# A change to a kernel

A Trainium2 kernel in raw Bass. Each change is traced through the code before it is run; then its result is given, and at the end why.

## The inputs

From the reference program:

~~~python
kernel_name = 'mk_dlrm_tower_d1_rec_r8_547c8e'
~~~

The reference program's inputs, by name, type and shape:

~~~text
r_bottom_output: float32 [512, 128]
ids: int32 [512, 26]
tbl_0: float32 [125000, 128]
tbl_1: float32 [1000, 128]
tbl_2: float32 [1000, 128]
tbl_3: float32 [12500, 128]
tbl_4: float32 [1000, 128]
tbl_5: float32 [12500, 128]
tbl_6: float32 [12500, 128]
tbl_7: float32 [12500, 128]
tbl_8: float32 [1250, 128]
tbl_9: float32 [12500, 128]
tbl_10: float32 [12500, 128]
tbl_11: float32 [12500, 128]
tbl_12: float32 [1250, 128]
tbl_13: float32 [1250, 128]
tbl_14: float32 [12500, 128]
tbl_15: float32 [1250, 128]
tbl_16: float32 [1000, 128]
tbl_17: float32 [1000, 128]
tbl_18: float32 [1000, 128]
tbl_19: float32 [1250, 128]
tbl_20: float32 [1000, 128]
tbl_21: float32 [1000, 128]
tbl_22: float32 [1250, 128]
tbl_23: float32 [1250, 128]
tbl_24: float32 [1000, 128]
tbl_25: float32 [1000, 128]
W_top1: float32 [479, 512]
b_top1: float32 [512]
W_top2: float32 [512, 256]
b_top2: float32 [256]
W_top3: float32 [256, 1]
~~~

## The kernel

This version passes the check below.

~~~python
from contextlib import ExitStack
import concourse.bass as bass
from concourse import mybir
F32 = mybir.dt.float32
F32R = mybir.dt.float32r
I32 = mybir.dt.int32
ALU = mybir.AluOpType
ACT = mybir.ActivationFunctionType
B = 512
D = 128
TABLES = 26
NF = TABLES + 1
LANES = 128
TILES = B // LANES
Q = 4
QP = 32
U = LANES // Q
LOOKED_UP = [1, 2, 4, 16, 17, 18, 20, 21]
GATHERED = [i for i in range(TABLES) if i not in LOOKED_UP]
SLOTS = [0] + [i + 1 for i in GATHERED] + [i + 1 for i in LOOKED_UP]
NG = len(GATHERED)
NL = len(LOOKED_UP)
TURNED = NG + 1
GROUP = 4
GROUPS = [range(a, min(a + GROUP, TURNED)) for a in range(0, TURNED, GROUP)]
ROWS = 1000
KP = 125
KC = ROWS // KP
HALF = KC // 2
DELTAS = NF // 2
ZG = 9
ZC = NF // ZG
ZK = ZG * DELTAS
H1, H2 = 512, 256
M1, M2 = H1 // 128, H2 // 128
GM = (Q - 1) * QP + NF
UNIT = 8
UNITS = U // UNIT
BANKS = 4
WARM_UP = 14
OH_RING, HL_RING, RAW_RING = 3, 2, 3
def work_order():
    turns = [("turn", t, g) for t in range(TILES) for g in range(len(GROUPS))]
    order = []
    for j in range(NL):
        order.append(("look", j, 0))
        if j:
            order.append(turns.pop(0))
    order.append(turns.pop(0))
    for t in range(TILES):
        while len(turns) > 1 and turns[1][1] <= t:
            order.append(turns.pop(0))
        if t >= 2:
            order += [("l2", t - 2, 0), ("l3", t - 2, 0), ("pairs", t - 1, 0)]
        if turns and turns[0][1] <= t:
            order.append(turns.pop(0))
        order.append(("gram", t, 0))
        if t == 0:
            while turns[0][1] == 1:
                order.append(turns.pop(0))
        if t == 1:
            order.append(("pairs", t - 1, 0))
        order.append(("gram", t, 1))
        if t >= 1:
            order.append(("l1", t - 1, 0))
    t = TILES - 1
    return order + [("pairs", t, 0), ("l2", t - 1, 0), ("l1", t, 0), ("l3", t - 1, 0), ("l2", t, 0), ("l3", t, 0)]
ORDER = work_order()
BANKS_OF = {"look": [0], "pairs": [0], "l1": [0, 1], "l2": [0, 1], "l3": [0], "gram": []}
USES = [(step, i, p) for step, i, part in ORDER for p in BANKS_OF.get(step, [part])]
def bank(step, i, part=0):
    return USES.index((step, i, part)) % BANKS
def tower(nc, bottom, ids, ids_t, tables, w1, b1, w2, b2, w3, out):
    ctx = ExitStack()
    with ctx:
        def sb(name, shape, dt=F32):
            return ctx.enter_context(nc.sbuf_tensor(name, shape, dt))
        def sem(name):
            return ctx.enter_context(nc.semaphore(name))
        ids_sb = sb("ids_sb", [128, TILES * TABLES], I32)
        bot = sb("bot", [128, TILES, D])
        rows = sb("rows", [128, TILES, NG, D])
        emb = sb("emb", [128, TILES, LANES, QP])
        gram = sb("gram", [128, 2, NF, U])
        pairs = sb("pairs", [128, NF - 1 + DELTAS, QP])
        z = sb("z", [128, NF * DELTAS])
        zt = sb("zt", [ZK, 2, ZC, LANES])
        h1 = sb("h1", [128, 2, M1, LANES])
        h2 = sb("h2", [128, 2, M2, LANES])
        y = sb("y", [1, B])
        raw = sb("raw", [KP, RAW_RING, KC * D])
        hi = sb("hi", [KP, HL_RING, KC * D], F32R)
        lo = sb("lo", [KP, HL_RING, KC * D], F32R)
        ids_b = sb("ids_b", [KP, HL_RING, B], I32)
        ids_f = sb("ids_f", [KP, HL_RING, B])
        onehot = sb("onehot", [KP, OH_RING, HALF, B], F32R)
        first_i = sb("first_i", [KP, 1], I32)
        first_f = sb("first_f", [KP, 1])
        ident = sb("ident", [128, 128])
        w1z = sb("w1z", [ZK, ZC, H1])
        w1b = sb("w1b", [128, H1])
        w2_sb = sb("w2_sb", [128, M1, H2])
        w3_sb = sb("w3_sb", [128, M2])
        b1_sb = sb("b1_sb", [128, M1])
        b2_sb = sb("b2_sb", [128, M2])
        ring = ctx.enter_context(nc.psum_tensor("ring", [128, BANKS, 512], F32))
        gps = ctx.enter_context(nc.psum_tensor("gps", [128, 2, UNIT, 128], F32))
        ids_in = sem("ids_in")
        bot_in = sem("bot_in")
        w_in = sem("w_in")
        raw_in = [sem(f"raw_in{k}") for k in range(RAW_RING)]
        idb_in = [sem(f"idb_in{j}") for j in range(NL)]
        rows_in = [[sem(f"rows_in{t}_{g}") for g in range(len(GROUPS))] for t in range(TILES)]
        out_done = sem("out_done")
        ident_set = sem("ident_set")
        blank_set = sem("blank_set")
        ones_set = sem("ones_set")
        pad_set = sem("pad_set")
        row_set = sem("row_set")
        row_ready = sem("row_ready")
        idf_ready = sem("idf_ready")
        hi_ready = sem("hi_ready")
        lo_ready = sem("lo_ready")
        oh_ready = sem("oh_ready")
        oh_used = sem("oh_used")
        turned = sem("turned")
        emb_look = sem("emb_look")
        emb_turned = sem("emb_turned")
        gram_done = sem("gram_done")
        cut_act = sem("cut_act")
        cut_dve = sem("cut_dve")
        pairs_ready = sem("pairs_ready")
        z_ready = sem("z_ready")
        pairs_done = sem("pairs_done")
        zt_ready = sem("zt_ready")
        l1_done = sem("l1_done")
        h1_act = sem("h1_act")
        h1_dve = sem("h1_dve")
        l2_done = sem("l2_done")
        h2_act = sem("h2_act")
        h2_dve = sem("h2_dve")
        l3_done = sem("l3_done")
        y_ready = sem("y_ready")
        def emb_slots(t, first, count):
            return emb[:, t, :, first:first + count].rearrange("d p f -> d f p")
        block = ctx.enter_context(nc.Block())
        @block.sync
        def _(sp):
            sp.dma_start(ids_sb[:], ids.rearrange("(p t) f -> p (t f)", t=TILES)).then_inc(ids_in, 16)
            def load_ids(j):
                if j >= HL_RING:
                    sp.wait_ge(idf_ready, j - HL_RING + 1)
                row = ids_t[LOOKED_UP[j]:LOOKED_UP[j] + 1, :]
                sp.dma_start(ids_b[:, j % HL_RING, :], row.broadcast_to([KP, B])).then_inc(idb_in[j], 16)
            for j in range(NL):
                load_ids(j)
                if j >= RAW_RING:
                    sp.wait_ge(lo_ready, j - RAW_RING + 1)
                sp.dma_start(raw[:, j % RAW_RING, :], tables[LOOKED_UP[j]].rearrange("(p k) d -> p (k d)", k=KC)
                             ).then_inc(raw_in[j % RAW_RING], 16)
                if j == RAW_RING - 1:
                    sp.dma_start(bot[:], bottom.rearrange("(p t) d -> p t d", t=TILES)).then_inc(bot_in, 16)
                    sp.dma_start(w1z[:], w1[0:ZC * ZK, :].rearrange("(c k) n -> k c n", c=ZC)).then_inc(w_in, 16)
                    sp.dma_start(w1b[:], w1[ZC * ZK:, :]).then_inc(w_in, 16)
                    sp.dma_start(w2_sb[:], w2.rearrange("(c k) n -> k c n", c=M1)).then_inc(w_in, 16)
                    sp.dma_start(w3_sb[:], w3).then_inc(w_in, 16)
                    sp.dma_start(b1_sb[:], b1).then_inc(w_in, 16)
                    sp.dma_start(b2_sb[:], b2).then_inc(w_in, 16)
            sp.wait_ge(y_ready, TILES)
            sp.dma_start(out.rearrange("b o -> o b"), y[:]).then_inc(out_done, 16)
            sp.wait_ge(out_done, 16)
        @block.gpsimd
        def _(pool):
            nc.gpsimd.iota(first_i[:], pattern=[[1, 1]], base=0, channel_multiplier=-KC).then_inc(row_set, 1)
            pool.wait_ge(ones_set, 1)
            nc.gpsimd.affine_select(out=ident[:], in_=ident[:], compare_op=ALU.is_equal, fill=0.0, base=0,
                                    pattern=[[-1, 128]], channel_multiplier=1).then_inc(ident_set, 1)
            pool.wait_ge(ids_in, 16)
            def gather(t, g):
                for slot in GROUPS[g]:
                    if slot == 0:
                        continue
                    table = GATHERED[slot - 1]
                    col = t * TABLES + table
                    nc.gpsimd.indirect_dma_start(
                        out=rows[:, t, slot - 1, :], out_offset=None, in_=tables[table],
                        in_offset=bass.IndirectOffsetOnAxis(ap=ids_sb[:, col:col + 1], axis=0),
                    ).then_inc(rows_in[t][g], 16)
            for t in range(TILES):
                for g in range(len(GROUPS)):
                    gather(t, g)
        @block.scalar
        def _(act):
            def float_ids(j):
                act.wait_ge(idb_in[j], 16)
                if j >= HL_RING:
                    act.wait_ge(oh_ready, 2 * (j - HL_RING + 1))
                if j == 0:
                    act.wait_ge(row_ready, 1)
                nc.scalar.activation(ids_f[:, j % HL_RING, :], ids_b[:, j % HL_RING, :], ACT.Identity,
                                     bias=first_f[:]).then_inc(idf_ready, 1)
            def split(j):
                act.wait_ge(raw_in[j % RAW_RING], 16 * (j // RAW_RING + 1))
                if j >= HL_RING:
                    act.wait_ge(oh_used, 2 * (j - HL_RING + 1))
                nc.scalar.copy(hi[:, j % HL_RING, :], raw[:, j % RAW_RING, :]).then_inc(hi_ready, 1)
            for step, t, part in ORDER:
                if step == "look":
                    if t == 0:
                        for j in range(HL_RING):
                            float_ids(j)
                            split(j)
                    elif t + 1 < NL:
                        float_ids(t + 1)
                        split(t + 1)
                    act.wait_ge(oh_used, 2 * (t + 1))
                    b = bank(step, t)
                    slot = TURNED + t
                    nc.scalar.copy(emb[:, :, :, slot], ring[:, b, :].rearrange("d (p t) -> d t p", t=TILES)
                                   ).then_inc(emb_look, 1)
                elif step == "turn":
                    act.wait_ge(turned, t * len(GROUPS) + part + 1)
                    b = bank(step, t, part)
                    slots = GROUPS[part]
                    n = len(slots)
                    nc.scalar.copy(emb_slots(t, slots[0], n),
                                   ring[:, b, 0:n * LANES].rearrange("d (f p) -> d f p", f=n)
                                   ).then_inc(emb_turned, 1)
                elif step == "gram":
                    if t == 0:
                        act.wait_ge(blank_set, 1)
                    if t >= 2:
                        act.wait_ge(pairs_ready, 2 * (t - 1))
                    for n in range(part * UNITS // 2, (part + 1) * UNITS // 2):
                        act.wait_ge(gram_done, t * UNITS + n + 1)
                        for q in (2, 3):
                            ins = nc.scalar.copy(
                                gram[QP * q:min(QP * q + QP, GM), t % 2, :, UNIT * n:UNIT * n + UNIT].rearrange("g f u -> g u f"),
                                gps[QP * q:min(QP * q + QP, GM), n % 2, :, NF * q:NF * q + NF])
                        ins.then_inc(cut_act, 1)
                elif step == "pairs":
                    if t >= 2:
                        act.wait_ge(l1_done, 2 * (t - 1))
                    act.wait_ge(pairs_done, t + 1)
                    b = bank(step, t)
                    nc.scalar.copy(zt[:, t % 2, :, :], ring[0:ZK, b, 0:ZC * LANES].rearrange("k (c p) -> k c p", c=ZC)
                                   ).then_inc(zt_ready, 1)
                elif step == "l1":
                    if t == 0:
                        act.wait_ge(w_in, 16 * 6)
                    if t >= 2:
                        act.wait_ge(l2_done, M2 * (t - 1))
                    b = bank(step, t, 0)
                    act.wait_ge(l1_done, 2 * t + 1)
                    for m in range(M1 // 2):
                        nc.scalar.activation(h1[:, t % 2, m, :], ring[:, b, m * LANES:(m + 1) * LANES], ACT.Relu,
                                             bias=b1_sb[:, m:m + 1]).then_inc(h1_act, 1)
                elif step == "l2":
                    if t >= 2:
                        act.wait_ge(l3_done, t - 1)
                    b = bank(step, t)
                    act.wait_ge(l2_done, M2 * t + 1)
                    nc.scalar.activation(h2[:, t % 2, 0, :], ring[:, b, 0:LANES], ACT.Relu,
                                         bias=b2_sb[:, 0:1]).then_inc(h2_act, 1)
                elif step == "l3":
                    b = bank(step, t)
                    act.wait_ge(l3_done, t + 1)
                    nc.scalar.copy(y[0:1, :].rearrange("o (u q t) -> o q u t", q=Q, t=TILES)[:, :, :, t],
                                   ring[0:1, b, 0:LANES].rearrange("o (q u) -> o q u", q=Q)
                                   ).then_inc(y_ready, 1)
        @block.vector
        def _(dve):
            nc.vector.memset(ident[:], 1.0).then_inc(ones_set, 1)
            dve.wait_ge(row_set, 1)
            nc.vector.tensor_copy(first_f[:], first_i[:]).then_inc(row_ready, 1)
            nc.vector.memset(emb[:, :, :, NF:QP], 0.0).then_inc(pad_set, 1)
            nc.vector.memset(gram[QP * (Q - 1):, :, :, :], 0.0).then_inc(blank_set, 1)
            for step, t, part in ORDER:
                if step == "look":
                    dve.wait_ge(idf_ready, t + 1)
                    for half in range(2):
                        n = 2 * t + half
                        if n >= OH_RING:
                            dve.wait_ge(oh_used, n - OH_RING + 1)
                        for k in range(HALF):
                            chunk = HALF * half + k
                            ins = nc.vector.tensor_scalar(onehot[:, n % OH_RING, k, :], ids_f[:, t % HL_RING, :],
                                                          float(chunk), None, ALU.is_equal)
                        ins.then_inc(oh_ready, 1)
                        if half == 0:
                            dve.wait_ge(hi_ready, t + 1)
                            if t >= HL_RING:
                                dve.wait_ge(oh_used, 2 * (t - HL_RING + 1))
                            nc.vector.tensor_tensor(lo[:, t % HL_RING, :], raw[:, t % RAW_RING, :],
                                                    hi[:, t % HL_RING, :].bitcast(F32),
                                                    ALU.subtract).then_inc(lo_ready, 1)
                elif step == "gram":
                    if t >= 2:
                        dve.wait_ge(pairs_ready, 2 * (t - 1))
                    for n in range(part * UNITS // 2, (part + 1) * UNITS // 2):
                        dve.wait_ge(gram_done, t * UNITS + n + 1)
                        for q in (0, 1):
                            ins = nc.vector.tensor_copy(
                                gram[QP * q:QP * q + QP, t % 2, :, UNIT * n:UNIT * n + UNIT].rearrange("g f u -> g u f"),
                                gps[QP * q:QP * q + QP, n % 2, :, NF * q:NF * q + NF])
                        ins.then_inc(cut_dve, 1)
                    if part == 0:
                        continue
                    dve.wait_ge(cut_dve, UNITS * (t + 1))
                    dve.wait_ge(cut_act, UNITS * (t + 1))
                    if t:
                        dve.wait_ge(z_ready, t)
                    nc.vector.transpose(pairs[:, 0:NF - 1, :], gram[:, t % 2, 1:NF, :]).then_inc(pairs_ready, 1)
                    nc.vector.transpose(pairs[:, NF - 1:, :], gram[:, t % 2, 0:DELTAS, :]).then_inc(pairs_ready, 1)
                    dve.wait_ge(pairs_ready, 2 * (t + 1))
                    if t:
                        dve.wait_ge(pairs_done, t)
                    start = pairs[:, 0, 0:1]
                    picked = bass.AP(start.tensor, start.offset, [list(start.ap[0]), [QP + 1, NF], [QP, DELTAS]])
                    nc.vector.tensor_copy(z[:].rearrange("p (g e) -> p g e", g=NF), picked).then_inc(z_ready, 1)
                elif step == "l1":
                    if t == 0:
                        dve.wait_ge(w_in, 16 * 6)
                    if t >= 2:
                        dve.wait_ge(l2_done, M2 * (t - 1))
                    b = bank(step, t, 1)
                    dve.wait_ge(l1_done, 2 * t + 2)
                    for n in range(M1 // 2):
                        m = M1 // 2 + n
                        nc.vector.tensor_scalar(h1[:, t % 2, m, :], ring[:, b, n * LANES:(n + 1) * LANES],
                                                b1_sb[:, m:m + 1], 0.0, ALU.add, ALU.max).then_inc(h1_dve, 1)
                elif step == "l2":
                    if t >= 2:
                        dve.wait_ge(l3_done, t - 1)
                    b = bank(step, t, 1)
                    dve.wait_ge(l2_done, M2 * t + 2)
                    nc.vector.tensor_scalar(h2[:, t % 2, 1, :], ring[:, b, 0:LANES],
                                            b2_sb[:, 1:2], 0.0, ALU.add, ALU.max).then_inc(h2_dve, 1)
        @block.tensor
        def _(pe):
            def wait_emptied(step, t, part=0):
                n = USES.index((step, t, part))
                if n < BANKS:
                    return
                was, i, g = USES[n - BANKS]
                if was == "look":
                    pe.wait_ge(emb_look, i + 1)
                elif was == "turn":
                    pe.wait_ge(emb_turned, i * len(GROUPS) + g + 1)
                elif was == "pairs":
                    pe.wait_ge(zt_ready, i + 1)
                elif was == "l1":
                    pe.wait_ge(h1_dve if g else h1_act, M1 // 2 * (i + 1))
                elif was == "l2":
                    pe.wait_ge(h2_dve if g else h2_act, i + 1)
                elif was == "l3":
                    pe.wait_ge(y_ready, i + 1)
            pe.wait_ge(ident_set, 1)
            for n in range(WARM_UP):
                nc.tensor.matmul(gps[:, 0, 0, :], ident[:], ident[:], start=True, stop=True)
            for step, t, part in ORDER:
                b = bank(step, t, part) if step != "gram" else None
                if step == "look":
                    wait_emptied(step, t)
                    pe.wait_ge(hi_ready, t + 1)
                    for half in range(2):
                        n = 2 * t + half
                        pe.wait_ge(oh_ready, n + 1)
                        for part_of in (hi, lo):
                            if part_of is lo and half == 0:
                                pe.wait_ge(lo_ready, t + 1)
                            for k in range(HALF):
                                chunk = HALF * half + k
                                mm = nc.tensor.matmul(ring[:, b, :],
                                                      part_of[:, t % HL_RING, chunk * D:(chunk + 1) * D],
                                                      onehot[:, n % OH_RING, k, :],
                                                      start=(chunk == 0 and part_of is hi),
                                                      stop=(chunk == KC - 1 and part_of is lo))
                        mm.then_inc(oh_used, 1)
                elif step == "turn":
                    if (t, part) == (0, 0):
                        pe.wait_ge(bot_in, 16)
                    slots = GROUPS[part]
                    wait_emptied(step, t, part)
                    pe.wait_ge(rows_in[t][part], 16 * sum(s > 0 for s in slots))
                    for n, slot in enumerate(slots):
                        src = rows[:, t, slot - 1, :] if slot else bot[:, t, :]
                        mm = nc.tensor.transpose(ring[:, b, n * LANES:(n + 1) * LANES], src, ident[:])
                    mm.then_inc(turned, 1)
                elif step == "gram":
                    if t == 0:
                        pe.wait_ge(emb_look, NL)
                        pe.wait_ge(pad_set, 1)
                    pe.wait_ge(emb_turned, (t + 1) * len(GROUPS))
                    for n in range(part * UNITS // 2, (part + 1) * UNITS // 2):
                        unit = t * UNITS + n
                        if unit >= 2:
                            pe.wait_ge(cut_act, unit - 1)
                            pe.wait_ge(cut_dve, unit - 1)
                        for k in range(UNIT):
                            four = emb[:, t, Q * (UNIT * n + k):Q * (UNIT * n + k + 1), :]
                            mm = nc.tensor.matmul(gps[0:GM, n % 2, k, 0:Q * NF], four.rearrange("d q f -> d (q f)")[:, 0:GM],
                                                  four[:, :, 0:NF], start=True, stop=True)
                        mm.then_inc(gram_done, 1)
                elif step == "pairs":
                    wait_emptied(step, t)
                    pe.wait_ge(z_ready, t + 1)
                    for c in range(ZC):
                        mm = nc.tensor.transpose(ring[0:ZK, b, c * LANES:(c + 1) * LANES],
                                                 z[:, c * ZK:(c + 1) * ZK], ident[:])
                    mm.then_inc(pairs_done, 1)
                elif step == "l1":
                    if t == 0:
                        pe.wait_ge(w_in, 16 * 6)
                    pe.wait_ge(zt_ready, t + 1)
                    for m in range(M1):
                        half, n = divmod(m, M1 // 2)
                        if n == 0:
                            wait_emptied(step, t, half)
                        o = ring[:, bank(step, t, half), n * LANES:(n + 1) * LANES]
                        nc.tensor.matmul(o, w1b[:, m * 128:(m + 1) * 128], emb[:, t, :, 0].rearrange("d (u q) -> d q u", q=Q),
                                         start=True, stop=False)
                        for c in range(ZC):
                            mm = nc.tensor.matmul(o, w1z[:, c, m * 128:(m + 1) * 128], zt[:, t % 2, c, :],
                                                  start=False, stop=(c == ZC - 1))
                        if n:
                            mm.then_inc(l1_done, 1)
                elif step == "l2":
                    for m in range(M2):
                        wait_emptied(step, t, m)
                        o = ring[:, bank(step, t, m), 0:LANES]
                        for k in range(M1):
                            half, n = divmod(k, M1 // 2)
                            if m == 0:
                                pe.wait_ge(h1_dve if half else h1_act, M1 // 2 * t + n + 1)
                            mm = nc.tensor.matmul(o, w2_sb[:, k, m * 128:(m + 1) * 128], h1[:, t % 2, k, :],
                                                  start=(k == 0), stop=(k == M1 - 1))
                        mm.then_inc(l2_done, 1)
                elif step == "l3":
                    wait_emptied(step, t)
                    for k in range(M2):
                        pe.wait_ge(h2_dve if k % 2 else h2_act, t + 1)
                        mm = nc.tensor.matmul(ring[0:1, b, 0:LANES], w3_sb[:, k:k + 1], h2[:, t % 2, k, :],
                                              start=(k == 0), stop=(k == M2 - 1))
                    mm.then_inc(l3_done, 1)
def pair_rows():
    rows = []
    for g in range(NF):
        for delta in range(1, DELTAS + 1):
            i, j = sorted((SLOTS[g], SLOTS[(g + delta) % NF]))
            rows.append(i * (2 * NF - i - 1) // 2 + j - i - 1)
    return rows
def kernel(**inputs):
    import numpy as np
    import concourse.bacc as bacc
    from concourse.bass_utils import run_bass_kernel_spmd
    nc = bacc.Bacc("TRN2", target_bir_lowering=False, num_devices=1)
    arrays = {}
    def given(name, array):
        array = np.ascontiguousarray(array)
        arrays[name] = array
        return nc.dram_tensor(name, array.shape, mybir.dt.from_np(array.dtype), kind="ExternalInput").ap()
    w1 = np.asarray(inputs["W_top1"])
    order = pair_rows() + list(range(NF * DELTAS, w1.shape[0]))
    ids = np.asarray(inputs["ids"])
    bottom_d = given("bottom", inputs["r_bottom_output"])
    ids_d = given("ids", ids)
    ids_t_d = given("ids_t", ids.T)
    tables_d = [given(f"tbl_{i}", inputs[f"tbl_{i}"]) for i in range(TABLES)]
    w1_d = given("w1", w1[order])
    b1_d = given("b1", np.asarray(inputs["b_top1"]).reshape(M1, 128).T)
    w2_d = given("w2", inputs["W_top2"])
    b2_d = given("b2", np.asarray(inputs["b_top2"]).reshape(M2, 128).T)
    w3_d = given("w3", np.asarray(inputs["W_top3"]).reshape(M2, 128).T)
    out_d = nc.dram_tensor("out", (B, 1), F32, kind="ExternalOutput").ap()
    tower(nc, bottom_d, ids_d, ids_t_d, tables_d, w1_d, b1_d, w2_d, b2_d, w3_d, out_d)
    return run_bass_kernel_spmd(nc, [arrays], core_ids=[0]).results[0]["out"]
~~~

## The check

Each version is built for the chip and then run in the instruction-level simulator with its race detector on. The run must end, and the outputs must be finite and agree with the reference within bounds. A version can fail by a data race, a semaphore race, a deadlock, NaN or inf, wrong values, a read of memory that it has not written, or a refusal by the build. The simulator fills memory that was never written with NaN and refuses most reads of bytes that still belong to an earlier tile.

## Change 1, to the kernel above

~~~diff
--- before.py
+++ after.py
@@ -47,17 +47,22 @@
         if j:
             order.append(turns.pop(0))
     order.append(turns.pop(0))
+    def turn(t, leave):
+        while turns and turns[0][1] <= t and sum(x[1] <= t for x in turns) > leave:
+            order.append(turns.pop(0))
     for t in range(TILES):
-        while len(turns) > 1 and turns[1][1] <= t:
-            order.append(turns.pop(0))
+        turn(t, 2)
         if t >= 2:
-            order += [("l2", t - 2, 0), ("l3", t - 2, 0), ("pairs", t - 1, 0)]
-        if turns and turns[0][1] <= t:
-            order.append(turns.pop(0))
+            order.append(("l2", t - 2, 0))
+        turn(t, 1)
+        if t >= 2:
+            order.append(("l3", t - 2, 0))
+        turn(t, 0)
+        if t >= 2:
+            order.append(("pairs", t - 1, 0))
         order.append(("gram", t, 0))
         if t == 0:
-            while turns[0][1] == 1:
-                order.append(turns.pop(0))
+            turn(1, 0)
         if t == 1:
             order.append(("pairs", t - 1, 0))
         order.append(("gram", t, 1))
@@ -172,6 +177,7 @@
         @block.gpsimd
         def _(pool):
             nc.gpsimd.iota(first_i[:], pattern=[[1, 1]], base=0, channel_multiplier=-KC).then_inc(row_set, 1)
+            nc.gpsimd.memset(gram[QP * (Q - 1):, :, :, :], 0.0).then_inc(blank_set, 1)
             pool.wait_ge(ones_set, 1)
             nc.gpsimd.affine_select(out=ident[:], in_=ident[:], compare_op=ALU.is_equal, fill=0.0, base=0,
                                     pattern=[[-1, 128]], channel_multiplier=1).then_inc(ident_set, 1)
@@ -274,7 +280,6 @@
             dve.wait_ge(row_set, 1)
             nc.vector.tensor_copy(first_f[:], first_i[:]).then_inc(row_ready, 1)
             nc.vector.memset(emb[:, :, :, NF:QP], 0.0).then_inc(pad_set, 1)
-            nc.vector.memset(gram[QP * (Q - 1):, :, :, :], 0.0).then_inc(blank_set, 1)
             for step, t, part in ORDER:
                 if step == "look":
                     dve.wait_ge(idf_ready, t + 1)
~~~

### Trace

1. Hunks.
- Hunk 1 (`work_order`): a helper `turn(t, leave)` replaces the pop loops. For t >= 2 the steps l2, l3 and pairs are interleaved with turns. This alters ORDER and USES, hence the `ring` bank of each use and the target of `wait_emptied`. Semaphore counts per step are unchanged.
- Hunk 2 (GpSimd): adds `memset(gram[96:, :, :, :], 0.0)` with `blank_set` +1, between `iota` and the `ones_set` wait.
- Hunk 3 (VectorE): removes the same memset and its `blank_set` increment. It carried no wait.

2. Constants. NG = 18, TURNED = 19, GROUPS = 0-3, 4-7, 8-11, 12-15, 16-18, so 5 groups and 20 turns Ttg. NL = 8, UNITS = 4, M1 = 4, M2 = 2, GM = 123.

3. New ORDER by hand. The prologue is unchanged: L0, L1 T00, L2 T01, L3 T02, L4 T03, L5 T04, L6 T10, L7 T11, then T12.
- t=0: the head T13 has tile 1 > 0, so the three `turn` calls pop nothing. G00, `turn(1,0)` pops T13, T14, then G01.
- t=1: the head is T20, nothing pops. G10, P0, G11, l1(0).
- t=2: five turns remain with tile <= 2. `turn(2,2)` pops T20, T21, T22. Then l2(0), T23, l3(0), T24, P1, G20, G21, l1(1).
- t=3: T30, T31, T32, l2(1), T33, l3(1), T34, P2, G30, G31, l1(2). `turns` is now empty, and `while turns and` guards the index.
- Tail: P3, l2(2), l1(3), l3(2), l2(3), l3(3).
All 20 turns appear once, in order, and all five turns of tile t precede Gt0. The old order at t=2 was T20..T23, l2, l3, P1, T24.

4. USES and banks. Indices 0-15 are the prologue, 16 T13, 17 T14, 18 P0, 19 l1(0,0), 20 l1(0,1). Then index:bank, with the previous owner n-4:
- 21 T20:1 (T14), 22 T21:2 (P0), 23 T22:3 (l1(0,0)), 24 l2(0,0):0 (l1(0,1)), 25 l2(0,1):1 (T20), 26 T23:2 (T21), 27 l3(0):3 (T22), 28 T24:0 (l2(0,0)), 29 P1:1 (l2(0,1)), 30 l1(1,0):2 (T23), 31 l1(1,1):3 (l3(0)).
- 32-42 repeat the pattern for t=3, shifted by 11: T30:0, T31:1, T32:2, l2(1):3,0, T33:1, l3(1):2, T34:3, P2:0, l1(2):1,2.
- 43 P3:3 (39 T34), 44 l2(2,0):0 (40 P2), 45 l2(2,1):1 (41 l1(2,0)), 46 l1(3,0):2 (42 l1(2,1)), 47 l1(3,1):3 (43 P3), 48 l3(2):0 (44), 49-50 l2(3):1,2 (45, 46), 51 l3(3):3 (47).

5. Can TensorE overwrite a bank still being read? Every ring step calls `wait_emptied`, which waits on the reader of `USES[n - BANKS]`. Values: index 21 waits `emb_turned` >= 10; 22 `zt_ready` >= 1; 23 `h1_act` >= 2; 24 `h1_dve` >= 2; 28 `h2_act` >= 1; 29 `h2_dve` >= 1; 31 `y_ready` >= 1; 43 `emb_turned` >= 20. Each use has one reading engine, and each of these semaphores has one incrementing engine whose increments keep their per-tile order. The turn reader runs only after `turned` >= 5t+part+1, and turns stay in sequence. Each bank therefore passes from its reader to its next writer through a semaphore.

6. Is there a wait cycle? All three engines walk the same ORDER, so a cycle between steps needs a wait on something produced by a later step. Tile 2, step by step:
- l2(0): TensorE needs `h1_act`, `h1_dve` from l1(0), earlier; ScalarE needs `l2_done` 1, VectorE 2, from the same step.
- l3(0): needs `h2_act`, `h2_dve` >= 1 from l2(0), earlier.
- P1: TensorE needs `z_ready` >= 2, made in VectorE's G11, which waits `pairs_done` >= 1 from P0, earlier.
- G20: TensorE waits `emb_turned` >= 15, reached at T24, earlier. ScalarE and VectorE wait `pairs_ready` >= 2 from G01.
- G21 on VectorE waits `pairs_done` >= 2 from P1, which stands before G20.
- l1(1): `zt_ready` >= 2 from P1.
For t=3: P2 on ScalarE waits `l1_done` >= 2 (l1(0)); l1(2) waits `l2_done` >= 2 (l2(0)); l2(2) waits `l3_done` >= 1 (l3(0)). The turns wait on `rows_in[t][g]`, from GpSimd, which waits only on `ones_set` and `ids_in`. Every dependency points backwards in ORDER or stays within its step.

7. Double-buffered SBUF under the new order. `zt[t%2]`, `h1[t%2]`, `h2[t%2]` are guarded by the explicit waits listed in step 6: P2 rewrites `zt` slot 0 after `l1_done` >= 2, l1(2) rewrites `h1` slot 0 after `l2_done` >= 2, l2(2) rewrites `h2` slot 0 after `l3_done` >= 1. `emb` has one region per tile and each turn writes its own slots once, so moving T23 and T24 creates no reuse.

8. The moved memset: is it legal? `gram` is an fp32 SBUF tensor, and the slice is partitions 96-127, 2 × 27 × 32 elements each. GpSimd has no PSUM operand here, and the Trainium skill, "GPSIMD Engine Reference", lists `memset` among that engine's common operations. The start is the fourth 32-partition block, the native partitions of cores 6 and 7.

9. Its neighbours on GpSimd. That page warns that consecutive Pool instructions are no barrier between cores. `iota` writes `first_i`, `affine_select` reads and writes `ident`; neither touches `gram`. `blank_set` has a single increment and a single wait value of 1.

10. Writers after the memset. ScalarE writes `gram[96:123]` for q = 3 in both slots. At t == 0 it runs `act.wait_ge(blank_set, 1)` before its first copy, and every later ScalarE copy is issued behind that wait. VectorE's copies cover q = 0, 1, partitions 0-63, outside the memset.

11. Readers after the memset. `nc.vector.transpose(..., gram[:, t % 2, 1:NF, :])` reads all 128 partitions, including 123-127, which only the memset writes. Previously the memset sat on VectorE itself; now is the read ordered after a GpSimd write? For t=0: memset completes, `blank_set` = 1, ScalarE passes its wait in G00, copies, and increments `cut_act` four times over G00 and G01. VectorE runs `dve.wait_ge(cut_act, UNITS * (t + 1))`, value 4, before the transposes. The chain GpSimd, ScalarE, VectorE is all semaphores. Slot 1 at t=1 lies behind `cut_act` >= 8, and the memset covered both slots, so partitions 123-127 hold zeros at the first read.

12. The removal on VectorE. The `emb` pad memset keeps `pad_set`, and the next instruction is the first look's `tensor_scalar` behind `idf_ready`, writing `onehot`. No wait left with the removed line.

13. Weighing. The reorder keeps bank handover computed from USES, keeps every semaphore count monotone in its old sequence, and has no forward wait. The arithmetic is untouched. The riskiest new access is VectorE's transpose reading `gram[123:128]` written by GpSimd, closed by `act.wait_ge(blank_set, 1)` followed by `dve.wait_ge(cut_act, UNITS * (t + 1))`. The residual risk is a builder refusal of the GpSimd memset on a partition-offset slice, which no printed line suggests. The version is expected to pass.

Verdict before the run: it passes the check (chance of passing: 91 in 100).

### Result

The version failed with a data race.

~~~text
RaceCondition: Serialization hazard (Pool instruction with Q7 core 6 writing SBUF partitions 96-111 then Pool instruction with Q7 core 0 writing SBUF partitions 96-111): the earlier instruction is Pool instruction #6 and engine Pool is only synchronized with Pool instructions through #4 when the current instruction issues; two Q7 cores both reading, or both writing, the same 16 SBUF partitions at the same time can corrupt data and hang the Pool engine (seen on trn2 hardware). Make the Pool engine wait for the earlier instruction's completion before it issues the current one.
Earlier instruction:
I-92 :  PL Iota out=[dt.int32@first_i_set:[[1, 125], [1, 1]]] pattern=[[1, 1]] base=0 channel_multiplier=-8  update:S[row_set]++1
Current instruction:
I-93 :  PL Memset out=[dt.float32@gram_set+165888:[[1728, 32], [1, 1728]]] mode=Const constant=0  update:S[blank_set]++1
~~~

## Trying a fix

The message sets Iota, whose Q7 core 6 writes partitions 96-111, against Memset, whose core 0 writes the same partitions. Cores are counted from the operand's start partition: `first_i` starts at 0, so 96-111 is core 6; `gram[QP * (Q - 1):, ...]` starts at 32 * 3 = 96, so it is core 0. Hunk 2 put that memset on GpSimd right behind `iota` with no wait; step 9 compared only tensors, and step 8 named cores 6 and 7. The same slip stands behind the memset: `affine_select` on `ident` starts at partition 0, so its cores 6 and 7 cover 96-127, and `ones_set` orders nothing on GpSimd. With the memset kept between `iota` and `affine_select`, the repair must supply completion of `iota` before the memset and of the memset before `affine_select`. `row_set` and `blank_set` already signal both.

~~~diff
--- before.py
+++ after.py
@@ -178,5 +178,7 @@
         def _(pool):
             nc.gpsimd.iota(first_i[:], pattern=[[1, 1]], base=0, channel_multiplier=-KC).then_inc(row_set, 1)
+            pool.wait_ge(row_set, 1)
             nc.gpsimd.memset(gram[QP * (Q - 1):, :, :, :], 0.0).then_inc(blank_set, 1)
+            pool.wait_ge(blank_set, 1)
             pool.wait_ge(ones_set, 1)
             nc.gpsimd.affine_select(out=ident[:], in_=ident[:], compare_op=ALU.is_equal, fill=0.0, base=0,
~~~

The memset issues only after `iota` has raised `row_set`, and `affine_select` only after the memset has raised `blank_set`, so neither pair can overlap. Each semaphore keeps its single increment and gains one more waiter. Neither new wait depends on another engine, so no cycle arises, and no memory is added. The remaining risk is a second fault in the new step order that the early stop hid; the bank and buffer waits make that unlikely. Chance of passing: 92 in 100.

The patched version passed the check.

The pass confirms that the memset between its two waits raises no race and that the check finds no fault in the new step order; the patched version was not run on a chip. The patch cures the overlap and keeps both parts of the change. It gives up any overlap of the memset with `iota` or `affine_select`. No run tested `pool.wait_ge(blank_set, 1)` alone, so the need for it rests on the core rule.

## Why change 1 failed

The deciding rule comes from the message: two Q7 cores must not both read, or both write, the same 16 partitions at once, whatever the tensors. The Trainium skill, "GPSIMD Engine Reference", says that consecutive Pool instructions are no barrier between cores. Before the change `iota` was followed by `affine_select`, which also starts at partition 0, so the same core served each block. The message reports corruption and hangs seen on trn2.

The trace in hindsight. Step 9 visited the right place and closed it wrongly: "`iota` writes `first_i`, `affine_select` reads and writes `ident`; neither touches `gram`." It cited the warning that Pool instructions are no barrier between cores, then tested only for a shared tensor. Step 8 supplied the false premise: "the native partitions of cores 6 and 7" assumed that the core follows the absolute partition, while cores are counted from the operand's start partition.

The printed shapes showed the overlap: `first_i` is `[KP, 1]`, partitions 0-124, the slice is 96-127, and no wait stood between the two lines. The memset was the only Pool compute instruction with a start partition other than 0.

Step 13 misplaced the risk: the transpose's read that it called the riskiest new access was ordered, and the builder refusal that it left as the residual risk did not occur. The order and banks of steps 3 and 4 recount correctly, and the patched version keeps that order and the waits of steps 10 and 11.

To carry over. When a GpSimd compute instruction is placed before or after another whose operand starts at a different partition, compare the partition ranges that both read, or that both write, not only their tensors. Count the cores from each operand's start partition. Where different cores meet on the same 16 partitions, look for a wait that orders the later instruction after the earlier one's completion, and do so on both sides of the new instruction.
